# A change to a kernel

A Trainium2 kernel in raw Bass. Each change is traced through the code before it is run; then its result is given, and at the end why.

## The inputs

From the reference program:

~~~python
kernel_name = 'mk_adaln_d2_jaxref_r8_8990a8'
~~~

The reference program's inputs, by name, type and shape:

~~~text
L0_attn_hidden_states: float32 [4, 1024, 128]
L0_attn_Wq: float32 [128, 1024]
L0_attn_Wk: float32 [128, 256]
L0_attn_Wv: float32 [128, 256]
L0_attn_Wo: float32 [1024, 128]
L0_ffn_gate_w: float32 [8, 128]
L0_ffn_w1: float32 [8, 128, 352]
L0_ffn_w2: float32 [8, 176, 128]
L0_c: float32 [4, 128]
L0_wmod: float32 [128, 768]
L1_attn_W_in: float32 [128, 256]
L1_attn_conv_w: float32 [128, 1, 4]
L1_attn_conv_b: float32 [128]
L1_attn_W_xproj: float32 [128, 33]
L1_attn_log_A: float32 [128, 16]
L1_attn_D_param: float32 [128]
L1_attn_W_out: float32 [128, 128]
L1_ffn_router_w: float32 [128, 8]
L1_ffn_w1: float32 [8, 128, 512]
L1_ffn_w2: float32 [8, 512, 128]
L1_ffn_bias: float32 [1, 1, 128]
L1_c: float32 [4, 128]
L1_wmod: float32 [128, 768]
~~~

## The kernel

This version passes the check below. Parts that the changes do not touch are left out, as marked.

~~~python
from contextlib import ExitStack
import numpy as np
import concourse.bass as bass
from concourse import mybir
F32 = mybir.dt.float32
F32R = mybir.dt.float32r
BF16 = mybir.dt.bfloat16
ALU = mybir.AluOpType
ACT = mybir.ActivationFunctionType
AX = mybir.AxisListType.X
P = 128
BATCH, SEQ, HID = 4, 1024, 128
TOK = BATCH * SEQ
TILES = TOK // P
TPB = SEQ // P
BANK = 512
H, HKV, D = 16, 4, 64
E0, F0 = 8, 176
E1, F1 = 8, 512
NST = 16
TAPS = 4
CAPACITY = TOK // E1
THETA = 10000.0
EPS = 1e-5
NEG = -1e30
class Count:
    def __init__(self, sem):
        self.sem, self.value = sem, 0
class Queues:
    ENGINES = ("tensor", "vector", "scalar", "gpsimd", "sync")
    def __init__(self, nc, ctx):
        self.nc, self.ctx = nc, ctx
        self.todo = {e: [] for e in self.ENGINES}
        self.counts = {}
        self.met = {}
    def count(self, name):
        if name not in self.counts:
            self.counts[name] = Count(self.ctx.enter_context(self.nc.semaphore(name)))
        return self.counts[name]
    def put(self, engine, issue, wait=(), signal=None, step=1):
        todo = self.todo[engine]
        for name, value in wait:
            if self.met.get((engine, name), 0) < value:
                self.met[engine, name] = value
                todo.append((None, self.counts[name].sem, value))
        if signal is None:
            todo.append((issue, None, 0))
            return None
        count = self.count(signal)
        count.value += step
        todo.append((issue, count.sem, step))
        return signal, count.value
    def pe(self, issue, wait=(), signal=None):
        return self.put("tensor", issue, wait, signal)
    def dve(self, issue, wait=(), signal=None):
        return self.put("vector", issue, wait, signal)
    def act(self, issue, wait=(), signal=None):
        return self.put("scalar", issue, wait, signal)
    def pool(self, issue, wait=(), signal=None):
        return self.put("gpsimd", issue, wait, signal)
    def dma(self, out, in_, signal, wait=(), engine="sync"):
        if in_.dtype == F32R:
            out, in_ = out.bitcast(F32), in_.bitcast(F32)
        return self.put(engine, lambda e: e.dma_start(out, in_), wait, signal, 16)
    def run(self):
        todo, self.todo = self.todo, {e: [] for e in self.ENGINES}
        def emit(e, items):
            for issue, sem, n in items:
                if issue is None:
                    e.wait_ge(sem, n)
                elif sem is None:
                    issue(e)
                else:
                    issue(e).then_inc(sem, n)
        with self.nc.Block() as block:
            for name in self.ENGINES:
                if todo[name]:
                    def body(e, items=todo[name]):
                        emit(e, items)
                    {"tensor": block.tensor, "vector": block.vector, "scalar": block.scalar,
                     "gpsimd": block.gpsimd, "sync": block.sync}[name](body)
def modulation(q, nc, layer, c_t, wmod, mod_t, gate_bc):
    with ExitStack() as ctx:
        ct = ctx.enter_context(nc.sbuf_tensor(f"ct{layer}", [P, BATCH], F32))
        sct = ctx.enter_context(nc.sbuf_tensor(f"sct{layer}", [P, BATCH], F32))
        wm = ctx.enter_context(nc.sbuf_tensor(f"wm{layer}", [P, 6 * HID], F32))
        sign = ctx.enter_context(nc.sbuf_tensor(f"sign{layer}", [P, BATCH, HID], F32))
        size = ctx.enter_context(nc.sbuf_tensor(f"size{layer}", [P, BATCH, HID], F32))
        ps_col = ctx.enter_context(nc.psum_tensor(f"ps_col{layer}", [P, 6, BATCH], F32))
        ps_row = [ctx.enter_context(nc.psum_tensor(f"ps_row{layer}{w}", [P, BATCH, HID], F32)) for w in range(2)]
        in_c = q.dma(ct[:, :], c_t, "mod_in")
        in_w = q.dma(wm[:, :], wmod, "mod_in")
        got_c = q.act(lambda e: e.activation(sct[:, :], ct[:, :], ACT.Silu), [in_w], "mod_silu")
        for j in range(6):
            cols = q.pe(lambda e, j=j: e.matmul(ps_col[:, j, :], wm[:, j * HID:(j + 1) * HID], sct[:, :],
                                                start=True, stop=True), [got_c, in_w], "mod_pe")
        t = q.dve(lambda e: e.tensor_copy(mod_t[:, :, :], ps_col[:, :, :]), [cols], "mod_dve")
        for j in (1, 4):
            q.dve(lambda e, j=j: e.tensor_scalar(mod_t[:, j, :], ps_col[:, j, :], 1.0, None, ALU.add), [t], "mod_dve")
        for w, j in enumerate((2, 5)):
            for b in range(BATCH):
                rows = q.pe(lambda e, w=w, j=j, b=b: e.matmul(
                    ps_row[w][:, b, :], sct[:, b:b + 1].to_broadcast([P, P]), wm[:, j * HID:(j + 1) * HID],
                    start=True, stop=True), (), "mod_pe")
            t = q.dve(lambda e, w=w: e.tensor_scalar(sign[:, :, :], ps_row[w][:, :, :], 0.0, 2.0, ALU.is_ge, ALU.mult),
                      [rows, t], "mod_dve")
            t = q.dve(lambda e: e.tensor_scalar(sign[:, :, :], sign[:, :, :], -1.0, None, ALU.add), [t], "mod_dve")
            t = q.dve(lambda e, w=w: e.tensor_tensor(size[:, :, :], ps_row[w][:, :, :], sign[:, :, :], ALU.mult),
                      [t], "mod_dve")
            t = q.dve(lambda e, w=w: e.scalar_tensor_tensor(gate_bc[w][:, :, :], size[:, :, :], 0.25, sign[:, :, :],
                                                            ALU.max, ALU.mult), [t], "mod_dve")
        q.run()
def layernorm_t(q, nc, name, x, mod_t, shift, scale, h_t, ident, eps):
    with ExitStack() as ctx:
        stats = ctx.enter_context(nc.sbuf_tensor(f"stats{name}", [P, TILES, 6], F32))
        mv = ctx.enter_context(nc.sbuf_tensor(f"mv{name}", [P, TILES, 2], F32))
        std = ctx.enter_context(nc.sbuf_tensor(f"std{name}", [P, TILES], F32))
        rstd = ctx.enter_context(nc.sbuf_tensor(f"rstd{name}", [P, TILES], F32))
        nmr = ctx.enter_context(nc.sbuf_tensor(f"nmr{name}", [P, TILES], F32))
        xn = ctx.enter_context(nc.sbuf_tensor(f"xn{name}", [P, TILES, HID], F32))
        ps = [ctx.enter_context(nc.psum_tensor(f"ps_ln{name}{i}", [P, BANK], F32)) for i in range(4)]
        for i in range(TILES):
            t = q.dve(lambda e, i=i: e.bn_stats(stats[:, i, :], x[:, i, :]), (), "ln_stats")
        for i in range(TILES):
            t = q.dve(lambda e, i=i: e.bn_aggr(mv[:, i, :], stats[:, i, :]), [t], "ln_stats")
        t_std = q.act(lambda e: e.activation(std[:, :], mv[:, :, 1], ACT.Sqrt, bias=eps[:, 0:1]), [t], "ln_std")
        t = q.dve(lambda e: e.reciprocal(rstd[:, :], std[:, :]), [t_std], "ln_stats")
        t = q.dve(lambda e: e.scalar_tensor_tensor(nmr[:, :], mv[:, :, 0], -1.0, rstd[:, :], ALU.mult, ALU.mult),
                  [t], "ln_stats")
        free = [None] * 4
        for i in range(TILES):
            put = q.dve if i % 2 else q.pool
            t_n = put(lambda e, i=i: e.tensor_scalar(xn[:, i, :], x[:, i, :], rstd[:, i:i + 1], nmr[:, i:i + 1],
                                                     ALU.mult, ALU.add), [t], "ln_norm_dve" if i % 2 else "ln_norm_pool")
            n = i // 4
            w = [t_n] + ([free[n % 4]] if i % 4 == 0 and free[n % 4] else [])
            t_t = q.pe(lambda e, i=i, n=n: e.transpose(ps[n % 4][:, (i % 4) * P:(i % 4 + 1) * P], xn[:, i, :],
                                                       ident[:, :]), w, "ln_tr")
            if i % 4 == 3:
                b = i // TPB
                cols = slice(n * BANK, (n + 1) * BANK)
                if n % 2:
                    free[n % 4] = q.dve(lambda e, n=n, b=b, cols=cols: e.tensor_scalar(
                        h_t[:, cols], ps[n % 4][:, :], mod_t[:, scale, b:b + 1], mod_t[:, shift, b:b + 1],
                        ALU.mult, ALU.add), [t_t], "ln_out_dve")
                else:
                    free[n % 4] = q.act(lambda e, n=n, b=b, cols=cols: e.activation(
                        h_t[:, cols], ps[n % 4][:, :], ACT.Identity, bias=mod_t[:, shift, b:b + 1],
                        scale=mod_t[:, scale, b:b + 1]), [t_t], "ln_out_act")
        q.run()
def attention(q, nc, a, h_t, gate_bc, ident, ident_b):
    G = H // HKV
    NPAIR = G // 2
    NQB = SEQ // P
    NCH = SEQ // BANK
    x = h_t[:, :].rearrange("p (t n) -> p t n", n=HID)
    with ExitStack() as ctx:
        def sb(name, shape, dt=F32):
            return ctx.enter_context(nc.sbuf_tensor(name, shape, dt))
        def pb(name, shape):
            return ctx.enter_context(nc.psum_tensor(name, shape, F32))
# ... lines 162 to 210 left out
        state = {"at": 0, "m_free": [], "o_free": [], "v_done": {}}
        def take(n):
            if state["at"] + n > 4:
                state["at"] = 0
            i = state["at"]
            state["at"] = (i + n) % 4
            return range(i, i + n), ring[:, i * BANK:(i + n) * BANK], sum((ring_free[j] for j in range(i, i + n)), [])
        def release(banks, tokens):
            for j in banks:
                ring_free[j] = tokens
# ... lines 221 to 224 left out
        def project(g):
# ... lines 226 to 228 left out
            def begin_v():
# ... lines 230 to 238 left out
                state["v_done"][g] = t
            def begin(weights, c):
                n = state["rotations"] = state.get("rotations", -1) + 1
                i = n % 2
                banks, ps, free = take(1)
                cols = slice(b * SEQ + c * BANK, b * SEQ + (c + 1) * BANK)
                cc = slice(c * BANK, (c + 1) * BANK)
                t = q.pe(lambda e: e.matmul(ps, weights, h_t[:, cols], start=True, stop=True), [loaded] + free, "proj_pe")
                old = state.get(("split", i), [])
                q.dve(lambda e: e.tensor_tensor(rot[i][:, :], ps, cos[:, cc], ALU.mult), [t] + old, "rot_dve")
                t = q.dve(lambda e: e.stream_shuffle(other[i][:, :], ps, [k ^ 1 for k in range(32)]), (), "rot_dve")
                release(banks, [t])
                t = q.pool(lambda e: e.tensor_tensor(other[i][:, :], other[i][:, :], sin[:, cc], ALU.mult), [t], "rot_pool")
                t = q.pool(lambda e: e.tensor_tensor(rot[i][:, :], rot[i][:, :], other[i][:, :], ALU.add), [t], "rot_pool")
                return i, t
            def begin_k(c):
                begun.append((split_k, c, *begin(wk[:, kv, :, :], c)))
            def begin_q(pair, c):
                w0 = (kv * NPAIR + pair) * P
                begun.append((split_q(pair), c, *begin(wq[:, w0:w0 + P], c)))
# ... lines 259 to 272 left out
            def split_q(pair):
                def run(c, i, t):
                    cc = slice(c * BANK, (c + 1) * BANK)
                    hi = []
                    for odd in range(2):
                        lo = D if odd else 0
                        h = 2 * pair + odd
                        t_hi = q.dve(lambda e, lo=lo, h=h: e.tensor_copy(x1[buf][lo:lo + D, h, cc], rot[i][lo:lo + D, :]),
                                     [t] + x_free.get((g - 2, pair), []), "q_split")
                        hi.append(t_hi)
                        ready_x[g, h, c] = q.dma(x2[buf][lo:lo + D, h, cc], x1[buf][lo:lo + D, h, cc],
                                                 f"x2_q{buf}", [t_hi, consts] + x_free.get((g - 2, pair), []))
                    for odd in range(2):
                        lo, far = (D, 0) if odd else (0, D)
                        h = 2 * pair + odd
                        t = q.dve(lambda e, lo=lo, far=far, h=h: e.tensor_tensor(
                            x1[buf][far:far + D, h, cc], rot[i][lo:lo + D, :], x1[buf][lo:lo + D, h, cc].bitcast(F32),
                            ALU.subtract), [hi[odd]], "q_split")
                        ready_x[g, h] = [t]
                    state["split", i] = [t]
                return run
            def split():
                f, c, i, t = begun.pop(0)
                f(c, i, t)
            def both(f, *args):
                def run():
                    f(*args)
                    if len(begun) > 1:
                        split()
                return run
# ... lines 303 to 306 left out
        def first_pass(g):
# ... lines 308 to 310 left out
            def exp_of(i):
                banks, ps, n, col, t_m = waiting.pop(0)
                t_e = q.act(lambda e: e.activation(ps[:, 0:n], ps[:, 0:n], ACT.Exp, bias=neg_m[buf][:, col:col + 1],
                                                   accum_out=row_l[buf][:, col:col + 1]), [t_m], "s1_exp")
                release(banks, [t_e])
                state["last_exp"] = t_e
            def unit(h, qb):
                def run():
                    n = (qb + 1) * P
                    banks, ps, free = take(-(-n // BANK))
                    col = h * NQB + qb
                    qs = slice(qb * P, (qb + 1) * P)
                    first = True
                    for c0 in range(0, n, BANK):
                        c1 = min(c0 + BANK, n)
                        diag = c1 == n
                        q.pe(lambda e, c0=c0, c1=c1: e.matmul(ps[:, c0:c1], x1[buf][:, h, qs], k1[g % 3][:, c0:c1],
                                                              start=True, stop=False),
                             (ready_k[g] + ready_x[g, h] + free) if first else ())
                        q.pe(lambda e, c0=c0, c1=c1, diag=diag: e.matmul(
                            ps[:, c0:c1], x1[buf][:, h, qs], kl_dup[:, c0:c1], start=False, stop=not diag))
                        first = False
                    t = q.pe(lambda e: e.matmul(ps[:, n - P:n], ident_b[:, :], mask_b[:, 0, :], start=False, stop=True),
                             [t_mask], "s1_pe")
                    t_m = q.dve(lambda e: e.tensor_reduce(neg_m[buf][:, col:col + 1], ps[:, 0:n], AX, ALU.max, negate=True),
                                [t] + state.get(("lse_free", g - 2), []), "s1_max")
                    a_done[g] = [t]
                    waiting.append((banks, ps, n, col, t_m))
                    if len(waiting) > 1:
                        exp_of(0)
# ... lines 341 to 368 left out
        def second_pass(g):
# ... lines 370 to 380 left out
            def product():
                (pair, c, kb, off, _, last), t_p, n = pending.pop(0)
                w = BANK - off
                for odd in range(2):
                    wait = [t_p[odd]] + ([state["v_done"][g]] + state["o_free"] if kb == 0 else [])
                    t = q.pe(lambda e, odd=odd: e.matmul(
                        ps_o[odd * D:(odd + 1) * D, off:BANK], v[buf][:, kb, :],
# ... lines 388 to 395 left out
            def step(item):
                def run():
                    pair, c, kb, off, diag, last = item
                    w = BANK - off
                    q0 = c * BANK + off
                    n = state.setdefault("steps", 0)
                    state["steps"] += 1
                    tokens = []
                    for odd in range(2):
                        h = 2 * pair + odd
                        ks = slice(kb * P, (kb + 1) * P)
                        wait = state.get(("s_free", odd), []) + state["rows", buf] + [ready_x[g, G - 1, NCH - 1]]
                        q.pe(lambda e, odd=odd, h=h, ks=ks: e.matmul(
                            ps_s[odd][:, 0:w], k1[g % 3][:, ks], x1[buf][:, h, q0:q0 + w], start=True, stop=False), wait)
                        t = q.pe(lambda e, odd=odd, h=h, ks=ks: e.matmul(
                            ps_s[odd][:, 0:w], k2[g % 3][odd][:, ks], x2[buf][:, h, q0:q0 + w], start=False, stop=not diag),
                            (), None if diag else "s2_pe")
                        if diag:
                            t = q.pe(lambda e, odd=odd: e.matmul(ps_s[odd][:, 0:P], ident_b[:, :], mask_b[:, 1, :],
                                                                 start=False, stop=True), (), "s2_pe")
                        t = q.act(lambda e, odd=odd: e.activation(prob[2 * (n % 2) + odd][:, 0:w], ps_s[odd][:, 0:w],
                                                                  ACT.Exp), [t] + state.get(("prob", n % 2), []), "s2_exp")
                        state["s_free", odd] = [t]
                        tokens.append(t)
                    x_free[g, pair] = [("s2_pe", q.counts["s2_pe"].value)]
                    if pending:
                        product()
                    pending.append((item, tokens, n))
# ... lines 424 to 429 left out
        def output(b):
            x_in = q.dma(x[:, b * TPB:(b + 1) * TPB, :], a["x"][b].rearrange("(t p) n -> p t n", p=P), f"x_again{b % 2}",
                         [h_done[b]])
            for n in range(TPB // 4):
# ... lines 434 to 445 left out
                state["m_free"] = [t_s]
                state["res"] = [q.pool(lambda e, tile=tile: e.tensor_tensor(
                    x[:, tile:tile + 4, :], x[:, tile:tile + 4, :], scaled[:, :, :], ALU.add), [t_s, x_in], "wo_add")]
            state["wo_pe"] = [t]
        h_done = {}
        groups = BATCH * HKV
        order = []
        def spread(steps, start):
            total = sum(cost for cost, _ in steps)
            used = 0.0
            for cost, step in steps:
                order.append((start + used / total, step))
                used += cost
            return total
        for g in range(groups):
            def projected(g=g):
                h_done[g // HKV] = ("proj_pe", q.counts["proj_pe"].value)
            turn = project(g)
            before_pair_1 = sum(cost for cost, _ in turn[:2 * NCH])
            total = spread(turn + [(0.0, projected)] + first_pass(g), g)
            lag = before_pair_1 / total
            spread(second_pass(g), g + 1 + lag - 1e-6)
        for _, step in sorted(order, key=lambda item: item[0]):
            step()
        q.run()
def route(q, nc, name, ctx, h_t, gate, loaded, iota, tri, capacity):
    NE = 8
    shape = [P, TILES, NE]
    combine = ctx.enter_context(nc.sbuf_tensor(f"combine{name}", shape, F32))
    with ExitStack() as own:
        def sb(n, s=shape):
            return own.enter_context(nc.sbuf_tensor(f"{n}{name}", s, F32))
        ps = own.enter_context(nc.psum_tensor(f"ps_route{name}", shape, F32))
        prob, tmp, cand = sb("r_prob"), sb("r_tmp"), sb("r_cand")
        mask = [sb("r_mask0"), sb("r_mask1")]
        top = [sb("r_top0", [P, TILES]), sb("r_top1", [P, TILES])]
        red = sb("r_red", [P, TILES])
        for i in range(TILES):
            t = q.pe(lambda e, i=i: e.matmul(ps[:, i, :], h_t[:, i * P:(i + 1) * P], gate[:, :], start=True, stop=True),
                     [loaded], "route_pe")
        chain = [t]
        def dve(f):
            chain[0] = q.dve(f, [chain[0]], "route_dve")
        def over(v):
            return v[:, :].rearrange("p (t o) -> p t o", o=1).to_broadcast(shape)
        io = iota[:, :].rearrange("p (o n) -> p o n", o=1).to_broadcast(shape)
        dve(lambda e: e.tensor_reduce(red[:, :], ps[:, :, :], AX, ALU.max))
        dve(lambda e: e.tensor_tensor(tmp[:, :, :], ps[:, :, :], over(red), ALU.subtract))
        chain[0] = q.act(lambda e: e.activation(tmp[:, :, :], tmp[:, :, :], ACT.Exp), [chain[0]], "route_exp")
        dve(lambda e: e.tensor_reduce(red[:, :], tmp[:, :, :], AX, ALU.add))
        dve(lambda e: e.reciprocal(red[:, :], red[:, :]))
        dve(lambda e: e.tensor_tensor(prob[:, :, :], tmp[:, :, :], over(red), ALU.mult))
        dve(lambda e: e.tensor_copy(tmp[:, :, :], prob[:, :, :]))
        for k in range(2):
            m, tp = mask[k], top[k]
            dve(lambda e, tp=tp: e.tensor_reduce(tp[:, :], tmp[:, :, :], AX, ALU.max))
            dve(lambda e, tp=tp: e.tensor_tensor(cand[:, :, :], tmp[:, :, :], over(tp), ALU.is_equal))
            dve(lambda e: e.tensor_scalar(cand[:, :, :], cand[:, :, :], -float(NE), float(NE), ALU.mult, ALU.add))
            dve(lambda e: e.tensor_tensor(cand[:, :, :], cand[:, :, :], io, ALU.add))
            dve(lambda e: e.tensor_reduce(red[:, :], cand[:, :, :], AX, ALU.min))
            dve(lambda e, m=m: e.tensor_tensor(m[:, :, :], io, over(red), ALU.is_equal))
            if k == 0:
                dve(lambda e, m=m: e.scalar_tensor_tensor(tmp[:, :, :], m[:, :, :], -2.0, tmp[:, :, :], ALU.mult, ALU.add))
        if capacity is None:
            dve(lambda e: e.tensor_tensor(red[:, :], top[0][:, :], top[1][:, :], ALU.add))
            dve(lambda e: e.tensor_scalar(red[:, :], red[:, :], 1e-20, None, ALU.add))
            dve(lambda e: e.reciprocal(red[:, :], red[:, :]))
            for k in range(2):
                dve(lambda e, k=k: e.tensor_tensor(top[k][:, :], top[k][:, :], red[:, :], ALU.mult))
        else:
            ones = sb("r_ones", [P, P])
            t_one = q.pool(lambda e: e.memset(ones[:, :], 1.0), (), "route_pool")
            ps_rank = own.enter_context(nc.psum_tensor(f"ps_rank{name}", shape, F32))
            ps_tot = own.enter_context(nc.psum_tensor(f"ps_tot{name}", shape, F32))
            run_a, run_b = sb("r_run_a"), sb("r_run_b")
            for k in range(2):
                t = q.pe(lambda e, k=k: e.matmul(ps_rank[:, :, :], tri[:, :], mask[k][:, :, :], start=True, stop=True),
                         [chain[0], t_one], "rank_pe")
                chain[0] = q.pe(lambda e, k=k: e.matmul(ps_tot[:, :, :], ones[:, :], mask[k][:, :, :], start=True, stop=True),
                                (), "rank_pe")
                dve(lambda e: e.memset(run_a[:, 0:1, :], 0.0))
                dve(lambda e: e.tensor_copy(run_a[:, 1:TILES, :], ps_tot[:, 0:TILES - 1, :]))
                src, dst = run_a, run_b
                s = 1
                while s < TILES:
                    dve(lambda e, s=s, src=src, dst=dst: e.tensor_copy(dst[:, 0:s, :], src[:, 0:s, :]))
                    dve(lambda e, s=s, src=src, dst=dst: e.tensor_tensor(
                        dst[:, s:TILES, :], src[:, s:TILES, :], src[:, 0:TILES - s, :], ALU.add))
                    src, dst = dst, src
                    s *= 2
                dve(lambda e, src=src: e.tensor_tensor(src[:, :, :], src[:, :, :], ps_rank[:, :, :], ALU.add))
                dve(lambda e, src=src, k=k: e.scalar_tensor_tensor(mask[k][:, :, :], src[:, :, :], float(capacity),
                                                                   mask[k][:, :, :], ALU.is_lt, ALU.mult))
        dve(lambda e: e.tensor_tensor(tmp[:, :, :], mask[0][:, :, :], over(top[0]), ALU.mult))
        dve(lambda e: e.tensor_tensor(cand[:, :, :], mask[1][:, :, :], over(top[1]), ALU.mult))
        dve(lambda e: e.tensor_tensor(combine[:, :, :], tmp[:, :, :], cand[:, :, :], ALU.add))
        q.run()
    return combine
def experts(q, nc, name, x, h_t, combine, gate_bc, up, down, fp, gated, bias_bc):
    NE = 8
    NCHUNK = TOK // BANK
    NF = 2 if gated else 4
    with ExitStack() as ctx:
        def sb(n, s):
            return ctx.enter_context(nc.sbuf_tensor(f"{n}{name}", s, F32))
        hid = [sb(f"hid{i}", [fp, NF, BANK]) for i in range(2)]
        silu = [sb(f"silu{i}", [fp, BANK]) for i in range(2)]
        acc = [sb(f"acc{i}", [P, 4, HID]) for i in range(2)]
        part = [sb(f"part{i}", [P, 4, HID]) for i in range(2)]
        ps_up = [ctx.enter_context(nc.psum_tensor(f"ps_up{name}{i}", [P, 2, BANK], F32)) for i in range(3)]
        ps_dn = [ctx.enter_context(nc.psum_tensor(f"ps_dn{name}{i}", [P, 4, HID], F32)) for i in range(2)]
        up_free, dn_free = [[], [], []], [[], []]
        hid_free, part_free, silu_free = [[], []], [[], []], [[], []]
        acc_done = {}
        units = [(n, e) for n in range(NCHUNK) for e in range(NE)]
        made = {}
        def up_stage(k):
            n, e = units[k]
            cols = slice(n * BANK, (n + 1) * BANK)
            for j in range(2):
                r = (2 * k + j) % 3
# ... lines 567 to 584 left out
        def down_stage(k):
            n, e = units[k]
            ps = ps_dn[k % 2]
            for i in range(4):
                for f in range(NF):
                    t = q.pe(lambda en, i=i, f=f: en.matmul(ps[:, i, :], hid[k % 2][:, f, i * P:(i + 1) * P], down(e, f),
                                                            start=f == 0, stop=f == NF - 1),
                             [made[k]] + dn_free[k % 2] if i == 0 and f == 0 else (), "dn_pe" if i == 3 and f == NF - 1 else None)
            hid_free[k % 2] = [t]
            w = combine[:, 4 * n:4 * n + 4, e:e + 1].to_broadcast([P, 4, HID])
            a = acc[n % 2]
            if e == 0:
                t = q.dve(lambda en: en.tensor_tensor(a[:, :, :], ps[:, :, :], w, ALU.mult),
                          [t] + acc_done.get(n - 2, []), "dn_dve")
                dn_free[k % 2] = [t]
                acc_done[n] = [t]
                return
            pt = part[k % 2]
            t = q.dve(lambda en: en.tensor_tensor(pt[:, :, :], ps[:, :, :], w, ALU.mult), [t] + part_free[k % 2], "dn_dve")
            dn_free[k % 2] = [t]
            t = q.pool(lambda en: en.tensor_tensor(a[:, :, :], a[:, :, :], pt[:, :, :], ALU.add),
                       [t] + acc_done[n], "dn_add")
            part_free[k % 2] = [t]
            acc_done[n] = [t]
            if e == NE - 1:
                b = n * 4 // TPB
                if bias_bc is not None:
                    t = q.pool(lambda en: en.tensor_tensor(a[:, :, :], a[:, :, :],
                                                           bias_bc[:, :, :].to_broadcast([P, 4, HID]), ALU.add),
                               [t], "dn_add")
                t = q.pool(lambda en: en.tensor_tensor(a[:, :, :], a[:, :, :], gate_bc[:, b:b + 1, :].to_broadcast([P, 4, HID]),
                                                       ALU.mult), [t], "dn_add")
                t = q.pool(lambda en: en.tensor_tensor(x[:, 4 * n:4 * n + 4, :], x[:, 4 * n:4 * n + 4, :], a[:, :, :], ALU.add),
                           [t], "dn_add")
                acc_done[n] = [t]
        for k in range(len(units)):
            up_stage(k)
            if k:
                down_stage(k - 1)
        down_stage(len(units) - 1)
        q.run()
def selective_scan(q, nc, a, x, h_t, gate_bc):
    FG = P // NST
    NG = HID // FG
    with ExitStack() as ctx:
        def sb(n, s=(P, SEQ), dt=F32):
            return ctx.enter_context(nc.sbuf_tensor(f"m_{n}", list(s), dt))
        def pb(n, s):
            return ctx.enter_context(nc.psum_tensor(f"m_{n}", s, F32))
        w_in, w_x, w_out = sb("w_in", (P, 2 * HID)), sb("w_x", (P, 2 * NST + 1)), sb("w_out", (P, HID))
# ... lines 635 to 669 left out
        nw = [0]
        def product(lhs, cols, wait):
            i = nw[0] % 2
            nw[0] += 1
            return i, q.pe(lambda e, i=i: e.matmul(ps_w[i][:, :], lhs, cols, start=True, stop=True),
                           wait + w_free[i], "mw_pe")
# ... lines 676 to 726 left out
        def groups(b):
            k = b % 2
            pend = []
            def gather(g, r, t_hc):
                for c in range(SEQ // BANK):
                    w0 = P - FG - FG * g
                    t = q.pe(lambda e, c=c: e.matmul(ps_y[c][:, :], fold[:, w0:w0 + P], hc[r][:, c * BANK:(c + 1) * BANK],
                                                     start=g == 0, stop=g == NG - 1),
                             [t_hc] + (old.get(("ysum", b - 1), []) if g == 0 else []), "my_pe")
                old["hc", r] = [t]
                return t
# ... lines 738 to 771 left out
            for n in range(TPB // 4):
# ... lines 773 to 779 left out
                t_s = q.dve(lambda e, i=i: e.tensor_tensor(
                    scaled[:, :, :], ps_w[i][:, :].rearrange("p (j n) -> p j n", j=4),
                    gate_bc[:, b:b + 1, :].to_broadcast([P, 4, HID]), ALU.mult), [t_o] + old.get("res", []), "mo_dve")
                w_free[i] = [t_s]
                tile = b * TPB + n * 4
                old["res"] = [q.pool(lambda e, tile=tile: e.tensor_tensor(
                    x[:, tile:tile + 4, :], x[:, tile:tile + 4, :], scaled[:, :, :], ALU.add), [t_s], "mo_add")]
        for _ in prepare(0):
            pass
        for b in range(BATCH):
            ahead = prepare(b + 1) if b + 1 < BATCH else iter(())
            for _ in groups(b):
                next(ahead, None)
                next(ahead, None)
            for _ in ahead:
                pass
        q.run()
def program(nc, a, out):
    with ExitStack() as ctx:
        q = Queues(nc, ctx)
        def sb(name, shape, dt=F32):
            return ctx.enter_context(nc.sbuf_tensor(name, shape, dt))
        ident, ident_b = sb("ident", [P, P]), sb("ident_b", [P, P], BF16)
        eps = sb("eps", [P, 1])
        first_h = sb("first_h", [P, TOK])
        mod_t = [sb(f"mod_t{i}", [P, 6, BATCH]) for i in range(2)]
        gates = [[sb(f"gate0{w}", [P, BATCH, HID]) for w in range(2)]]
        q.dma(ident[:, :], a["ident"], "in0")
        with nc.sbuf_tensor("x_in", [P, TILES, HID], F32) as x_in:
          t = q.dma(x_in[:, :, :], a["x"].rearrange("b (t p) n -> p (b t) n", p=P), "in0")
          q.dve(lambda e: e.tensor_copy(ident_b[:, :], ident[:, :]), [t], "c0")
          q.dve(lambda e: e.memset(eps[:, :], EPS), (), "c0")
          modulation(q, nc, 0, a["c_t0"], a["wmod0"], mod_t[0], gates[0])
          layernorm_t(q, nc, "0", x_in, mod_t[0], 0, 1, first_h, ident, eps)
        attention(q, nc, a, first_h, gates[0][0], ident, ident_b)
        x = first_h[:, :].rearrange("p (t n) -> p t n", n=HID)
        h_t = sb("h_t", [P, TOK])
        gates.append([sb(f"gate1{w}", [P, BATCH, HID]) for w in range(2)])
        modulation(q, nc, 1, a["c_t1"], a["wmod1"], mod_t[1], gates[1])
        layernorm_t(q, nc, "1", x, mod_t[0], 3, 4, h_t, ident, eps)
        with ExitStack() as own:
            w1 = own.enter_context(nc.sbuf_tensor("w1_0", [P, E0, 4, F0 // 2], F32))
            w2 = own.enter_context(nc.sbuf_tensor("w2_0", [F0 // 2, E0, 2, HID], F32))
            gate = own.enter_context(nc.sbuf_tensor("gate_0", [P, E0], F32))
            iota = own.enter_context(nc.sbuf_tensor("iota_0", [P, E0], F32))
            q.dma(gate[:, :], a["gate_w"], "in1")
            t = q.dma(iota[:, :], a["iota"], "in1")
            src = a["w1_0"].rearrange("e h (s c f) -> h e c s f", s=2, c=2)
            for e_ in range(E0):
                for c in range(2):
                    t = q.dma(w1[:, e_, 2 * c:2 * c + 2, :], src[:, e_, c, :, :], "in1")
            t = q.dma(w2[:, :, :, :], a["w2_0"].rearrange("e (c f) n -> f e c n", c=2), "in1")
            combine = route(q, nc, "0", own, h_t, gate, t, iota, None, None)
            experts(q, nc, "0", x, h_t, combine, gates[0][1], lambda e, j: w1[:, e, j, :], lambda e, f: w2[:, e, f, :],
                    F0 // 2, True, None)
        layernorm_t(q, nc, "2", x, mod_t[1], 0, 1, h_t, ident, eps)
        selective_scan(q, nc, a, x, h_t, gates[1][0])
        layernorm_t(q, nc, "3", x, mod_t[1], 3, 4, h_t, ident, eps)
        with ExitStack() as own:
            w1 = own.enter_context(nc.sbuf_tensor("w1_1", [P, E1, F1], F32))
            w2 = own.enter_context(nc.sbuf_tensor("w2_1", [P, E1, F1 // P, HID], F32))
            gate = own.enter_context(nc.sbuf_tensor("gate_1", [P, E1], F32))
            iota = own.enter_context(nc.sbuf_tensor("iota_1", [P, E1], F32))
            tri = own.enter_context(nc.sbuf_tensor("tri", [P, P], F32))
            bias = own.enter_context(nc.sbuf_tensor("bias", [P, 1, HID], F32))
            q.dma(gate[:, :], a["router_w"], "in2")
            q.dma(iota[:, :], a["iota"], "in2")
            q.dma(tri[:, :], a["tri"], "in2")
            q.dma(bias[:, :, :], a["bias"].to_broadcast([P, 1, HID]), "in2")
            q.dma(w1[:, :, :], a["w1_1"].rearrange("e h f -> h e f"), "in2")
            t = q.dma(w2[:, :, :, :], a["w2_1"].rearrange("e (c f) n -> f e c n", f=P), "in2")
            combine = route(q, nc, "1", own, h_t, gate, t, iota, tri, CAPACITY)
            experts(q, nc, "1", x, h_t, combine, gates[1][1], lambda e, j: w1[:, e, j * P:(j + 1) * P],
                    lambda e, f: w2[:, e, f, :], P, False, bias)
        t = q.dma(out.rearrange("b (t p) n -> p (b t) n", p=P), x[:, :, :], "out")
        q.put("sync", lambda e: e.nop(), [t])
        q.run()
def constants():
    inv = (1.0 / THETA ** (np.arange(0, D, 2, dtype=np.float32) / np.float32(D))).astype(np.float32)
    freqs = np.arange(SEQ, dtype=np.float32)[:, None] * inv[None, :]
    emb = np.concatenate([freqs, freqs], axis=-1)[:, 0::2].astype(np.float32)
    cos, sin = np.cos(emb).T, np.sin(emb).T
    cos = np.repeat(cos, 2, axis=0)
    sin = np.repeat(sin, 2, axis=0) * np.tile(np.array([-1.0, 1.0], np.float32), D // 2)[:, None]
    i = np.arange(P)
    later = (i[None, :] > i[:, None]).astype(np.float32)
    fg = P // NST
    j = np.arange(HID // fg * P)
    w = np.arange(2 * P - fg)
    return {
        "cos": np.tile(cos, (2, 1)).astype(np.float32),
        "sin": np.tile(sin, (2, 1)).astype(np.float32),
        "masks": np.stack([later * np.float32(NEG), later.T * np.float32(NEG)], axis=1).astype(np.float32),
        "ident": np.eye(P, dtype=np.float32),
        "tri": later,
        "iota": np.tile(np.arange(E0, dtype=np.float32), (P, 1)),
        "sel": (i[:, None] == j[None, :] // NST).astype(np.float32),
        "fold": (w[None, :] == P - fg + i[:, None] // NST).astype(np.float32),
    }
def kernel(**inputs):
    import concourse.bacc as bacc
    from concourse.bass_utils import run_bass_kernel_spmd
    arr = {k: np.asarray(v) for k, v in inputs.items()}
# ... lines 883 to 898 left out
    for name, value in fields.items():
        value = np.ascontiguousarray(value)
        arrays[f"in_{name}"] = value
        aps[name] = nc.dram_tensor(f"in_{name}", value.shape, mybir.dt.from_np(value.dtype), kind="ExternalInput").ap()
    out = nc.dram_tensor("out_x", (BATCH, SEQ, HID), F32, kind="ExternalOutput").ap()
# ... lines 904 to 907 left out
~~~

## The check

Each version is built for the chip and then run in the instruction-level simulator with its race detector on. The run must end, and the outputs must be finite and agree with the reference within bounds. A version can fail by a data race, a semaphore race, a deadlock, NaN or inf, wrong values, a read of memory that it has not written, or a refusal by the build. The simulator fills memory that was never written with NaN and refuses most reads of bytes that still belong to an earlier tile.

## Change 1, to the kernel above

~~~diff
--- before.py
+++ after.py
@@ -4,6 +4,7 @@
 from concourse import mybir
 F32 = mybir.dt.float32
 F32R = mybir.dt.float32r
+I32 = mybir.dt.int32
 BF16 = mybir.dt.bfloat16
 ALU = mybir.AluOpType
 ACT = mybir.ActivationFunctionType
@@ -79,7 +80,7 @@
                         emit(e, items)
                     {"tensor": block.tensor, "vector": block.vector, "scalar": block.scalar,
                      "gpsimd": block.gpsimd, "sync": block.sync}[name](body)
-def modulation(q, nc, layer, c_t, wmod, mod_t, gate_bc):
+def modulation(q, nc, layer, c_t, wmod, mod_t, gate_bc, rows_bc=None):
     with ExitStack() as ctx:
         ct = ctx.enter_context(nc.sbuf_tensor(f"ct{layer}", [P, BATCH], F32))
         sct = ctx.enter_context(nc.sbuf_tensor(f"sct{layer}", [P, BATCH], F32))
@@ -109,15 +110,23 @@
                       [t], "mod_dve")
             t = q.dve(lambda e, w=w: e.scalar_tensor_tensor(gate_bc[w][:, :, :], size[:, :, :], 0.25, sign[:, :, :],
                                                             ALU.max, ALU.mult), [t], "mod_dve")
+        if rows_bc is not None:
+            for w, j in enumerate((3, 4)):
+                for b in range(BATCH):
+                    rows = q.pe(lambda e, w=w, j=j, b=b: e.matmul(
+                        ps_row[w][:, b, :], sct[:, b:b + 1].to_broadcast([P, P]), wm[:, j * HID:(j + 1) * HID],
+                        start=True, stop=True), [t], "mod_pe")
+                q.dve(lambda e, w=w: e.tensor_scalar(rows_bc[w][:, :, :], ps_row[w][:, :, :], float(w), None, ALU.add),
+                      [rows], "mod_dve")
         q.run()
-def layernorm_t(q, nc, name, x, mod_t, shift, scale, h_t, ident, eps):
+def layernorm_t(q, nc, name, x, mod_t, shift, scale, h_t, ident, eps, rows_bc=None, h=None):
     with ExitStack() as ctx:
         stats = ctx.enter_context(nc.sbuf_tensor(f"stats{name}", [P, TILES, 6], F32))
         mv = ctx.enter_context(nc.sbuf_tensor(f"mv{name}", [P, TILES, 2], F32))
         std = ctx.enter_context(nc.sbuf_tensor(f"std{name}", [P, TILES], F32))
         rstd = ctx.enter_context(nc.sbuf_tensor(f"rstd{name}", [P, TILES], F32))
         nmr = ctx.enter_context(nc.sbuf_tensor(f"nmr{name}", [P, TILES], F32))
-        xn = ctx.enter_context(nc.sbuf_tensor(f"xn{name}", [P, TILES, HID], F32))
+        xn = h if h is not None else ctx.enter_context(nc.sbuf_tensor(f"xn{name}", [P, TILES, HID], F32))
         ps = [ctx.enter_context(nc.psum_tensor(f"ps_ln{name}{i}", [P, BANK], F32)) for i in range(4)]
         for i in range(TILES):
             t = q.dve(lambda e, i=i: e.bn_stats(stats[:, i, :], x[:, i, :]), (), "ln_stats")
@@ -133,13 +142,20 @@
             t_n = put(lambda e, i=i: e.tensor_scalar(xn[:, i, :], x[:, i, :], rstd[:, i:i + 1], nmr[:, i:i + 1],
                                                      ALU.mult, ALU.add), [t], "ln_norm_dve" if i % 2 else "ln_norm_pool")
             n = i // 4
+            if rows_bc is not None:
+                for op, r in ((ALU.mult, 1), (ALU.add, 0)):
+                    t_n = put(lambda e, i=i, op=op, r=r: e.tensor_tensor(xn[:, i, :], xn[:, i, :], rows_bc[r][:, i // TPB, :], op),
+                              [t_n], "ln_norm_dve" if i % 2 else "ln_norm_pool")
             w = [t_n] + ([free[n % 4]] if i % 4 == 0 and free[n % 4] else [])
             t_t = q.pe(lambda e, i=i, n=n: e.transpose(ps[n % 4][:, (i % 4) * P:(i % 4 + 1) * P], xn[:, i, :],
                                                        ident[:, :]), w, "ln_tr")
             if i % 4 == 3:
                 b = i // TPB
                 cols = slice(n * BANK, (n + 1) * BANK)
-                if n % 2:
+                if rows_bc is not None:
+                    free[n % 4] = q.act(lambda e, n=n, cols=cols: e.activation(h_t[:, cols], ps[n % 4][:, :], ACT.Copy),
+                                        [t_t], "ln_out_act")
+                elif n % 2:
                     free[n % 4] = q.dve(lambda e, n=n, b=b, cols=cols: e.tensor_scalar(
                         h_t[:, cols], ps[n % 4][:, :], mod_t[:, scale, b:b + 1], mod_t[:, shift, b:b + 1],
                         ALU.mult, ALU.add), [t_t], "ln_out_dve")
@@ -471,7 +487,11 @@
 def route(q, nc, name, ctx, h_t, gate, loaded, iota, tri, capacity):
     NE = 8
     shape = [P, TILES, NE]
-    combine = ctx.enter_context(nc.sbuf_tensor(f"combine{name}", shape, F32))
+    if capacity is None:
+        combine = ctx.enter_context(nc.sbuf_tensor(f"combine{name}", shape, F32))
+    else:
+        slot = ctx.enter_context(nc.sbuf_tensor("slot", [P, 2, TILES], I32))
+        weight = ctx.enter_context(nc.sbuf_tensor("weight", [P, 2, TILES], F32))
     with ExitStack() as own:
         def sb(n, s=shape):
             return own.enter_context(nc.sbuf_tensor(f"{n}{name}", s, F32))
@@ -534,8 +554,16 @@
                     src, dst = dst, src
                     s *= 2
                 dve(lambda e, src=src: e.tensor_tensor(src[:, :, :], src[:, :, :], ps_rank[:, :, :], ALU.add))
-                dve(lambda e, src=src, k=k: e.scalar_tensor_tensor(mask[k][:, :, :], src[:, :, :], float(capacity),
-                                                                   mask[k][:, :, :], ALU.is_lt, ALU.mult))
+                late = 2.0 * NE * capacity
+                dve(lambda e, src=src: e.tensor_scalar(tmp[:, :, :], src[:, :, :], float(capacity), late, ALU.is_ge, ALU.mult))
+                dve(lambda e, src=src: e.tensor_tensor(tmp[:, :, :], tmp[:, :, :], src[:, :, :], ALU.add))
+                dve(lambda e: e.scalar_tensor_tensor(tmp[:, :, :], io, float(capacity), tmp[:, :, :], ALU.mult, ALU.add))
+                dve(lambda e, k=k: e.tensor_tensor(tmp[:, :, :], tmp[:, :, :], mask[k][:, :, :], ALU.mult))
+                dve(lambda e: e.tensor_reduce(red[:, :], tmp[:, :, :], AX, ALU.add))
+                dve(lambda e, k=k: e.tensor_copy(slot[:, k, :], red[:, :]))
+                dve(lambda e, k=k: e.tensor_copy(weight[:, k, :], top[k][:, :]))
+            q.run()
+            return slot, weight
         dve(lambda e: e.tensor_tensor(tmp[:, :, :], mask[0][:, :, :], over(top[0]), ALU.mult))
         dve(lambda e: e.tensor_tensor(cand[:, :, :], mask[1][:, :, :], over(top[1]), ALU.mult))
         dve(lambda e: e.tensor_tensor(combine[:, :, :], tmp[:, :, :], cand[:, :, :], ALU.add))
@@ -622,6 +650,119 @@
             if k:
                 down_stage(k - 1)
         down_stage(len(units) - 1)
+        q.run()
+def capacity_experts(q, nc, x, h, slot, weight, w1_in, w2, bias_bc, gate_bc, ident, slots_in, slots_out, out):
+    NE, NF = E1, F1 // P
+    NSLOT = NE * CAPACITY
+    SB = CAPACITY // P
+    with ExitStack() as ctx:
+        def sb(n, s, dt=F32):
+            return ctx.enter_context(nc.sbuf_tensor(f"c_{n}", s, dt))
+        got = sb("got", [P, 2, TILES, HID])
+        w_stage = [sb(f"w_stage{i}", [P, F1]) for i in range(2)]
+        w_hi, w_lo = ([sb(f"{n}{i}", [P, F1], F32R) for i in range(2)] for n in ("w_hi", "w_lo"))
+        rows = [sb(f"rows{i}", [P, SB, HID]) for i in range(2)]
+        xt_hi, xt_lo = ([sb(f"{n}{i}", [P, CAPACITY], F32R) for i in range(2)] for n in ("xt_hi", "xt_lo"))
+        hid = [sb(f"hid{i}", [P, NF, CAPACITY]) for i in range(2)]
+        res = [sb(f"res{i}", [P, SB, HID]) for i in range(2)]
+        acc = [sb(f"acc{i}", [P, 4, HID]) for i in range(2)]
+        ps_up = [ctx.enter_context(nc.psum_tensor(f"c_up{i}", [P, 2, BANK], F32)) for i in range(2)]
+        ps_tr = [ctx.enter_context(nc.psum_tensor(f"c_tr{i}", [P, BANK], F32)) for i in range(2)]
+        ps_dn = [ctx.enter_context(nc.psum_tensor(f"c_dn{i}", [P, SB, HID], F32)) for i in range(2)]
+        def scatter(k):
+            for i in range(TILES):
+                t = q.put("gpsimd", lambda e, i=i, k=k: e.indirect_dma_start(
+                    slots_in[k][:, :], bass.IndirectOffsetOnAxis(ap=slot[:, k, i:i + 1], axis=0), h[:, i, :], None,
+                    bounds_check=NSLOT - 1, oob_is_err=False), (), f"scatter{k}", 16)
+            return t
+        def gather(k, written):
+            for i in range(TILES):
+                n = k * TILES + i
+                yield i, q.put("gpsimd", lambda e, i=i, k=k: e.indirect_dma_start(
+                    got[:, k, i, :], None, slots_out[k][:, :], bass.IndirectOffsetOnAxis(ap=slot[:, k, i:i + 1], axis=0),
+                    bounds_check=NSLOT - 1, oob_is_err=False), written + [zeroed], f"gather{n % 8}", 16)
+        zeroed = q.dve(lambda e: e.memset(got[:, :, :, :], 0.0), (), "got_zero")
+        scattered = [scatter(0), scatter(1)]
+        free = {}
+        made = {}
+        def begin(n):
+            k, e_, i = n // NE, n % NE, n % 2
+            t_w = q.dma(w_stage[i][:, :], w1_in[e_], f"c_w{i}", free.get(("stage", i), []))
+            t_h = q.dve(lambda e: e.tensor_copy(w_hi[i][:, :], w_stage[i][:, :]), [t_w] + free.get(("up", i), []), "c_wsplit")
+            t_w = q.dve(lambda e: e.tensor_tensor(w_lo[i][:, :], w_stage[i][:, :], w_hi[i][:, :].bitcast(F32), ALU.subtract),
+                        [t_h], "c_wsplit")
+            free["stage", i] = [t_w]
+            t = q.dma(rows[i][:, :, :], slots_in[k][e_ * CAPACITY:(e_ + 1) * CAPACITY, :].rearrange("(s p) n -> p s n", p=P),
+                      f"c_rows{i}", [scattered[k]] + free.get(("rows", i), []))
+            for j in range(SB):
+                t_t = q.pe(lambda e, j=j: e.transpose(ps_tr[i][:, j * P:(j + 1) * P], rows[i][:, j, :], ident[:, :]),
+                           [t] + free.get(("tr", i), []) if j == 0 else (), "c_tr" if j == SB - 1 else None)
+            free["rows", i] = [t_t]
+            t = q.dve(lambda e: e.tensor_copy(xt_hi[i][:, :], ps_tr[i][:, :]), [t_t] + free.get(("up", i), []), "c_xsplit")
+            t = q.dve(lambda e: e.tensor_tensor(xt_lo[i][:, :], ps_tr[i][:, :], xt_hi[i][:, :].bitcast(F32), ALU.subtract),
+                      [t], "c_xsplit")
+            free["tr", i] = [t]
+            for j in range(NF // 2):
+                for m in range(2):
+                    f = slice((2 * j + m) * P, (2 * j + m + 1) * P)
+                    parts = ((w_hi, xt_hi), (w_hi, xt_lo), (w_lo, xt_hi))
+                    for p, (w, xx) in enumerate(parts):
+                        t_u = q.pe(lambda e, j=j, m=m, f=f, w=w, xx=xx, p=p: e.matmul(
+                            ps_up[j][:, m, :], w[i][:, f], xx[i][:, :], start=p == 0, stop=p == 2),
+                            [t, t_w] + free.get(("ps", j), []) if m == 0 and p == 0 else (),
+                            "c_up" if m == 1 and p == 2 else None)
+                t_g = q.act(lambda e, j=j: e.activation(hid[i][:, 2 * j:2 * j + 2, :], ps_up[j][:, :, :], ACT.Gelu_apprx_tanh),
+                            [t_u] + free.get(("hid", i), []), "c_gelu")
+                free["ps", j] = [t_g]
+            free["up", i] = [t_u]
+            made[n] = t_g
+        def end(n):
+            e_, i = n % NE, n % 2
+            for j in range(SB):
+                for f in range(NF):
+                    t = q.pe(lambda e, j=j, f=f: e.matmul(ps_dn[i][:, j, :], hid[i][:, f, j * P:(j + 1) * P], w2[:, e_, f, :],
+                                                          start=f == 0, stop=f == NF - 1),
+                             [made[n]] + free.get(("dn", i), []) if j == 0 and f == 0 else (),
+                             "c_dn" if j == SB - 1 and f == NF - 1 else None)
+            free["hid", i] = [t]
+            t = q.act(lambda e: e.activation(res[i][:, :, :], ps_dn[i][:, :, :], ACT.Copy), [t] + free.get(("res", i), []), "c_res")
+            free["dn", i] = [t]
+            t = q.dma(slots_out[n // NE][e_ * CAPACITY:(e_ + 1) * CAPACITY, :].rearrange("(s p) n -> p s n", p=P), res[i][:, :, :],
+                      f"c_out{i}", [t])
+            free["res", i] = [t]
+        def results(k):
+            return free["res", 0] + free["res", 1]
+        for n in range(2 * NE):
+            begin(n)
+            if n:
+                end(n - 1)
+            if n == NE:
+                for _ in gather(0, results(0)):
+                    pass
+        end(2 * NE - 1)
+        state = {}
+        tokens = dict(gather(1, results(1)))
+        first = {i: (f"gather{i % 8}", 16 * (i // 8 + 1)) for i in range(TILES)}
+        def wide(v):
+            return v.rearrange("p (t o) -> p t o", o=1).to_broadcast([P, 4, HID])
+        def mix(m):
+            ts = slice(4 * m, 4 * m + 4)
+            a, b = acc[m % 2], m * 4 // TPB
+            t = q.dve(lambda e: e.tensor_tensor(a[:, :, :], got[:, 0, ts, :], wide(weight[:, 0, ts]), ALU.mult),
+                      [first[i] for i in range(4 * m, 4 * m + 4)] + state.get(m % 2, []), "c_mix")
+            t_1 = q.dve(lambda e: e.tensor_tensor(got[:, 1, ts, :], got[:, 1, ts, :], wide(weight[:, 1, ts]), ALU.mult),
+                        [tokens[i] for i in range(4 * m, 4 * m + 4)], "c_mix")
+            t = q.dve(lambda e: e.tensor_tensor(a[:, :, :], a[:, :, :], bias_bc[:, :, :].to_broadcast([P, 4, HID]), ALU.add),
+                      [t], "c_mix")
+            t = q.dve(lambda e: e.tensor_tensor(a[:, :, :], a[:, :, :], got[:, 1, ts, :], ALU.add), [t, t_1], "c_mix")
+            t = q.dve(lambda e: e.tensor_tensor(a[:, :, :], a[:, :, :], gate_bc[:, b:b + 1, :].to_broadcast([P, 4, HID]), ALU.mult),
+                      [t], "c_mix")
+            t = q.dve(lambda e: e.tensor_tensor(x[:, ts, :], x[:, ts, :], a[:, :, :], ALU.add), [t], "c_mix")
+            state[m % 2] = [t]
+            q.dma(out[b, (m * 4 % TPB) * P:(m * 4 % TPB + 4) * P, :].rearrange("(t p) n -> p t n", p=P), x[:, ts, :], "out", [t])
+        for m in range(TILES // 4):
+            mix(m)
+        q.put("sync", lambda e: e.nop(), [("out", q.counts["out"].value)])
         q.run()
 def selective_scan(q, nc, a, x, h_t, gate_bc):
     FG = P // NST
@@ -804,18 +945,27 @@
         first_h = sb("first_h", [P, TOK])
         mod_t = [sb(f"mod_t{i}", [P, 6, BATCH]) for i in range(2)]
         gates = [[sb(f"gate0{w}", [P, BATCH, HID]) for w in range(2)]]
+        slots_in, slots_out = ([nc.dram_tensor(f"{n}{k}", (E1 * CAPACITY, HID), F32, kind="Internal").ap()
+                                for k in range(2)] for n in ("slots_in", "slots_out"))
+        zeros = sb("zeros", [P, 1, HID])
+        t_zero = q.pool(lambda e: e.memset(zeros[:, :, :], 0.0), (), "zeros")
         q.dma(ident[:, :], a["ident"], "in0")
         with nc.sbuf_tensor("x_in", [P, TILES, HID], F32) as x_in:
           t = q.dma(x_in[:, :, :], a["x"].rearrange("b (t p) n -> p (b t) n", p=P), "in0")
           q.dve(lambda e: e.tensor_copy(ident_b[:, :], ident[:, :]), [t], "c0")
           q.dve(lambda e: e.memset(eps[:, :], EPS), (), "c0")
           modulation(q, nc, 0, a["c_t0"], a["wmod0"], mod_t[0], gates[0])
+          for k in range(2):
+              t_zero = q.dma(slots_in[k].rearrange("(s p) n -> p s n", p=P), zeros[:, :, :].to_broadcast([P, E1 * CAPACITY // P, HID]),
+                             "slots_zero", [t_zero])
           layernorm_t(q, nc, "0", x_in, mod_t[0], 0, 1, first_h, ident, eps)
+        q.put("sync", lambda e: e.nop(), [t_zero])
         attention(q, nc, a, first_h, gates[0][0], ident, ident_b)
         x = first_h[:, :].rearrange("p (t n) -> p t n", n=HID)
         h_t = sb("h_t", [P, TOK])
         gates.append([sb(f"gate1{w}", [P, BATCH, HID]) for w in range(2)])
-        modulation(q, nc, 1, a["c_t1"], a["wmod1"], mod_t[1], gates[1])
+        rows_bc = [sb(f"rows_bc{w}", [P, BATCH, HID]) for w in range(2)]
+        modulation(q, nc, 1, a["c_t1"], a["wmod1"], mod_t[1], gates[1], rows_bc)
         layernorm_t(q, nc, "1", x, mod_t[0], 3, 4, h_t, ident, eps)
         with ExitStack() as own:
             w1 = own.enter_context(nc.sbuf_tensor("w1_0", [P, E0, 4, F0 // 2], F32))
@@ -834,9 +984,8 @@
                     F0 // 2, True, None)
         layernorm_t(q, nc, "2", x, mod_t[1], 0, 1, h_t, ident, eps)
         selective_scan(q, nc, a, x, h_t, gates[1][0])
-        layernorm_t(q, nc, "3", x, mod_t[1], 3, 4, h_t, ident, eps)
         with ExitStack() as own:
-            w1 = own.enter_context(nc.sbuf_tensor("w1_1", [P, E1, F1], F32))
+            h = own.enter_context(nc.sbuf_tensor("h_nat", [P, TILES, HID], F32))
             w2 = own.enter_context(nc.sbuf_tensor("w2_1", [P, E1, F1 // P, HID], F32))
             gate = own.enter_context(nc.sbuf_tensor("gate_1", [P, E1], F32))
             iota = own.enter_context(nc.sbuf_tensor("iota_1", [P, E1], F32))
@@ -846,14 +995,10 @@
             q.dma(iota[:, :], a["iota"], "in2")
             q.dma(tri[:, :], a["tri"], "in2")
             q.dma(bias[:, :, :], a["bias"].to_broadcast([P, 1, HID]), "in2")
-            q.dma(w1[:, :, :], a["w1_1"].rearrange("e h f -> h e f"), "in2")
             t = q.dma(w2[:, :, :, :], a["w2_1"].rearrange("e (c f) n -> f e c n", f=P), "in2")
-            combine = route(q, nc, "1", own, h_t, gate, t, iota, tri, CAPACITY)
-            experts(q, nc, "1", x, h_t, combine, gates[1][1], lambda e, j: w1[:, e, j * P:(j + 1) * P],
-                    lambda e, f: w2[:, e, f, :], P, False, bias)
-        t = q.dma(out.rearrange("b (t p) n -> p (b t) n", p=P), x[:, :, :], "out")
-        q.put("sync", lambda e: e.nop(), [t])
-        q.run()
+            layernorm_t(q, nc, "3", x, mod_t[1], 3, 4, h_t, ident, eps, rows_bc, h)
+            slot, weight = route(q, nc, "1", own, h_t, gate, t, iota, tri, CAPACITY)
+            capacity_experts(q, nc, x, h, slot, weight, a["w1_1"], w2, bias, gates[1][1], ident, slots_in, slots_out, out)
 def constants():
     inv = (1.0 / THETA ** (np.arange(0, D, 2, dtype=np.float32) / np.float32(D))).astype(np.float32)
     freqs = np.arange(SEQ, dtype=np.float32)[:, None] * inv[None, :]
~~~

### Trace

1. Inventory, in diff order.
 - `I32` added.
 - `modulation`: optional `rows_bc`, eight more matmuls into `ps_row[0..1]`, two DVE adds, semaphores `mod_pe` and `mod_dve`.
 - `layernorm_t`: optional `rows_bc` and `h`; `xn` becomes `h`, two in-place ops per tile, all evacuation moves to ACT.
 - `route`: `slot` [P,2,32] int32 and `weight` [P,2,32] replace `combine` when there is a capacity.
 - `capacity_experts`: new; indirect DMAs on gpsimd, `scatter0/1`, `gather0..7`, `c_*` semaphores, 8 PSUM banks.
 - `program`: internal DRAM `slots_in`/`slots_out`, `zeros`, `slots_zero`, `rows_bc`, `h_nat`; `w1_1` and the old output DMA go.

2. `modulation`. Does a new matmul overwrite a bank that DVE still reads? Each matmul carries `[t]`, the last gate op, which waits on the op that read `ps_row[1]`; the chain covers `ps_row[0]` too. For w=0, DVE reads bank `ps_row[0]` while PE fills `ps_row[1]`, a different bank. `rows_bc[0]` holds column block 3 plus 0 and `rows_bc[1]` block 4 plus 1, which match shift 3 and scale 4. The banks are safe.

3. `layernorm_t`, call "3". Tile 0 on Pool: normalise into `h[:,0,:]`, then multiply by `rows_bc[1][:,0,:]`, then add `rows_bc[0]`; each waits on its own predecessor's token. Tile 1 does the same on DVE. The transpose waits on the rebound `t_n`, so on the add. Bank n%4 is refilled at n=4 only after `free[0]`, the ACT copy's token. Tile 31 uses batch 31//8=3. `rows_bc` was written in an earlier `q.run()`. Ordered and in bounds.

4. `route`. The exclusive prefix over 32 tiles doubles with s=1,2,4,8,16; `src` ends as `run_b`. Then `tmp = (pos>=512)*8192 + pos`, plus `512*e`, times the one-hot mask, summed. A kept token gives 0..4095; a dropped one gives at least 8704, beyond `NSLOT - 1` = 4095. The largest value, 8192+4095+3584=15871, is exact in fp32 and converts exactly to int32. `tmp` is overwritten, but the top-2 selection is over by then. For k=1 the matmuls wait on `chain[0]`, the `weight` copy, so `ps_rank` is free. Capacity stays per choice k, as the removed `is_lt` line had it. Part of the function is shared and printed; the arithmetic agrees with the replaced masks.

5. Who writes `slots_in` rows that no token fills? `zeros` is memset on Pool, and each DMA of `slots_in` waits on it in turn; the tokens reach `("slots_zero", 32)`. The sync `nop` waits for 32 in attention's block, long before any scatter. Rows are therefore defined, and unfilled slots read as zero.

6. Scatter. `scatter(0)` issues 32 DMAs, each stepping `scatter0` by 16; the returned token is 512, the full total. `begin(0)` waits for 512 before loading rows. The kept indices within one choice are distinct, so no row is written twice. The token is a total, which no partial mixture can reach.

7. `begin` and `end`. n=0: `w_stage[0]`, `w_hi[0]`, `w_lo[0]`; n=2 reuses `w_stage[0]` after `c_wsplit`, and `w_hi[0]` after `("up",0)`. `rows[0]` is reloaded after the `c_tr` of n=0. `xt_hi` waits on `("up", i)`; `ps_tr[i]` on `("tr", i)`; `ps_up[j]` on its GELU; `hid[i]` on `c_dn`. `c_out0`: end(8) writes `res[0]` only after `c_out0` reaches 64, so the wait for 64 cannot borrow from the fifth DMA. At n=8, `results(0)` gives 64 on both `c_out0` and `c_out1`, which covers ends 0 to 7. Three F32R products per output (hi·hi, hi·lo, lo·hi) keep the precision. The four groups in a `ps_dn` bank run one after another. This pipeline has its waits.

8. Space. PSUM: 2×2 + 2 + 2 = 8 banks, exactly all. SBUF in this phase: four 16 KiB tensors (`first_h`, `h_t`, `h_nat`, `w2`), `got` 32 KiB, `hid` 16 KiB and roughly 45 KiB of small tensors, about 157 KiB, well under the usable 208 KiB. The attention and scan totals cannot be formed because lines are left out; their growth is 0.5 and 4.5 KiB.

9. Gather. `gather(0)` issues n=0..31 on gpsimd with `f"gather{n % 8}"`. Semaphore `gather0` receives the DMAs of tiles 0, 8, 16, 24 for k=0, then 0, 8, 16, 24 for k=1. What lies between tiles 0 and 8 on the queue? Their only waits are `written + [zeroed]`; `put` drops repeats through `met`, so after the first gather the other 31 carry no wait. All four k=0 DMAs on `gather0` can be in flight together.

10. The consumer: `first = {i: (f"gather{i % 8}", 16 * (i // 8 + 1))}`. `mix(0)` waits for `gather0..3` ≥ 16 and then reads `got[:,0,0:4,:]`. Must 16 on `gather0` mean that tile 0 landed? The Trainium skill's DMA page says SWDGE posts +1 from each of 16 engines, and that with two DMAs in flight on one semaphore an intermediate multiple of 16 can be reached by the later DMA's early increments. Tile 0 could supply 15 and tile 8 one. The same page says DMAs from one issuing engine are not ordered by their queue. Nothing here restores the order.

11. Does something earlier on DVE close it? Before `mix(0)`, DVE runs the splits of `begin(15)`, which depend on `c_w1`, `c_rows1` and `c_tr`, not on any gather. DVE may well arrive late, but that is timing, not a dependency. The second op waits on `tokens[0]` = (`gather0`, 80), after the first has already read. That 80 is itself intermediate: tiles 0, 8, 16, 24 of k=1 raise the count to 80, 96, 112, 128 without a wait between them. Only tiles 24 to 31 of k=1 wait on a total. The question stays open and becomes the finding.

12. The remaining mix. `a` is reused after `state[m % 2]`; `got[:,1,ts,:]` is scaled in place and added after `t_1`; dropped rows stay at the memset zero, which precedes the gathers through `zeroed`. The `out` DMAs cover tiles 4m..4m+3 of batch m//2, and the final `nop` waits on the total 8×16=128. Values come out right if the gathers have landed.

13. Weighing. Slots, zeroing, the expert pipeline and space hold. The fault met first should be the wait on `gather0` ≥ 16 (and its siblings), which increments of different in-flight DMAs can meet; an unordered read of `got` is its consequence. The main doubt is whether the detector treats gathers from one Pool queue as ordered. The forecast is a semaphore race.

Verdict before the run: it fails with a semaphore race (chance of passing: 27 in 100).

### Result

The version failed with a semaphore race.

~~~text
SemaphoreRace: DVE (I-19324) waits for semaphore $194 gather0 >= 16, which can be met by Pool (I-19753) (incremented it to 16) and also by Pool (I-19825) (incremented it to 64): on hardware the wait may pass after either.
~~~

## Trying a fix

Steps 10 and 11 found it. The DVE wait `gather0 >= 16` is `first[0]` in `mix(0)`. Pool I-19753 is tile 0's gather and I-19825 tile 24's, the fourth increment, both for k=0. Every semaphore from `gather0` to `gather7` needs its final total, 128, in both products.

~~~diff
--- before.py
+++ after.py
@@ -743,5 +743,5 @@
         state = {}
         tokens = dict(gather(1, results(1)))
-        first = {i: (f"gather{i % 8}", 16 * (i // 8 + 1)) for i in range(TILES)}
+        first = tokens = {i: tokens[TILES - 8 + i % 8] for i in range(TILES)}
         def wide(v):
             return v.rearrange("p (t o) -> p t o", o=1).to_broadcast([P, 4, HID])
~~~

Each semaphore receives four gathers per choice, eight in all, so 128 needs every increment, and no gather follows. Tiles 24 to 31 of k=1 carry these tokens; both products then wait on them. All gathers are queued and wait on nothing from `mix`, so no cycle forms. No memory or semaphore is added. The remaining risk is a fault in `capacity_experts` that this message hid, such as the detector's view of indirect DMAs or the final values. Chance of passing: 85 in 100.

The patched version passed the check.

The run confirms the cause: with totals of 128 the semaphore race is gone and no hidden fault shows; the patched version was not run on a chip. The patch cures the fault but adds more order than needed. The first products also wait for k=1 gathers, and `mix(0)` waits for tiles up to 27. That gives up the overlap of k=0 mixing with the k=1 gathers. No other place needs mending.

## Why change 1 failed

The DMA page of the Trainium skill says that, with two DMAs in flight on one semaphore, a wait for the first one's count can pass before its data has landed. So where no wait stands between their issues, a wait on that semaphore proves that the data landed only at the full count of everything that can be in flight on it. Before the change these lines had no gathers; `experts` summed in SBUF through `acc`.

The fault is real on a chip: a later gather can fill an earlier one's count, and the page reports stale reads seen on trn2. Here `got` could still hold the `memset` zeros. Whether timing exposes it was not run.

The trace in hindsight. The forecast was right, by the real cause. Steps 9, 10 and 11 decided it and hold. The result settles the doubt of step 13: Pool queue order does not shield the wait from the detector. The second instance named in step 11, the wait at 80, is absent from the patched version, where both products wait for 128. Step 8 left the attention and scan totals unformed because of omitted lines; the patched version, with the same buffers, shows that they fit.

To carry over. When a change puts several DMAs on one semaphore with no wait between their issues, check that each consumer waits for the total of all that can be in flight, not for a multiple of 16 below it, or else give each DMA in flight its own semaphore.
